# A change to a kernel

A Trainium2 kernel in raw Bass. Each change is traced through the code before it is run; then its result is given, and at the end why.

## The inputs

From the reference program:

~~~python
kernel_name = 'mk_xattn_seq_d1_seqx_r4_12f0f5'
~~~

The reference program's inputs, by name, type and shape:

~~~text
x: float32 [16, 112, 256]
ctx_1024: float32 [16, 375, 256]
mask_BxS_bf0: bool [16, 112]
L0_xattn_sa_wqkv: float32 [256, 768]
L0_xattn_sa_wproj: float32 [256, 256]
L0_xattn_sa_bproj: float32 [256]
L0_xattn_ed_wkv: float32 [256, 512]
L0_xattn_ed_wq: float32 [256, 256]
L0_xattn_ed_wproj: float32 [256, 256]
L0_xattn_ed_bproj: float32 [256]
L0_xattn_ff_w1: float32 [256, 1024]
L0_xattn_ff_b1: float32 [1024]
L0_xattn_ff_w2: float32 [1024, 256]
L0_xattn_ff_b2: float32 [256]
L0_xattn_ln1_g: float32 [256]
L0_xattn_ln1_b: float32 [256]
L0_xattn_ln2_g: float32 [256]
L0_xattn_ln2_b: float32 [256]
L0_xattn_ln3_g: float32 [256]
L0_xattn_ln3_b: float32 [256]
~~~

## The kernel

This version passes the check below. Parts that the changes do not touch are left out, as marked.

~~~python
from contextlib import ExitStack
import concourse.bass as bass
from concourse import mybir
F32 = mybir.dt.float32
F32R = mybir.dt.float32r
BF16 = mybir.dt.bfloat16
U8 = mybir.dt.uint8
U32 = mybir.dt.uint32
ALU = mybir.AluOpType
ACT = mybir.ActivationFunctionType
AX_X = mybir.AxisListType.X
P = 128
H = 16
BG = 4
EPS = 1e-5
MASKED = -1e30
SLOTS = 6
K_PART = (0, 1, 2, 0, 1, 0)
Q_PART = (0, 0, 0, 1, 1, 2)
MISC_BANKS, MAX_BANKS, SCORE_BANKS = 2, 3, 2
PROB_SLOTS = 6
LEAD = 2
MISC_READER = {"xT": "act", "qk1": "dve", "v1": "act", "ff1": "act", "sT": "act", "k2": "dve", "v2": "act", "ff2": "dve",
               "o1": "dve", "o2": "act", "o3": "dve", "xq": "act", "q2": "dve"}
def head_steps(kt):
    return [("load_tgt",), ("stats1",), ("norm1",)] + [("xT", k) for k in range(kt)] + [("split_x",)]
def group_steps(kt):
    nf = 4 * kt
    units = 2 * BG
    def chunks(u):
        return 1 if u < BG else 3
    quarters = [(u, g) for u in range(units) for g in range(4)]
    def maxima(u, g):
        heads = [g] if u < BG else range(4 * g, 4 * g + 4)
        return [[("max", u, i)] for i in heads] + [[("diag", u, g)]]
    def attention(first, last, fill, before_scores):
        qs = [q for q in quarters if first <= q[0] <= last]
        out = [x for q in qs[:LEAD] for part in maxima(*q) for x in part] + before_scores
        for n, (u, g) in enumerate(qs):
            ahead = maxima(*qs[n + LEAD]) if n + LEAD < len(qs) else []
            own = [[("score", u, g, c)] for c in range(chunks(u))]
# ... lines 42 to 49 left out
    def src_T(b):
        return [("sT", b, k) for k in range(kt)] + [("split_s", b)]
    def src_k(b):
        return [("k2", b, m) for m in range(kt)] + [("stack_k2", b)]
    def src_v(b):
        return [("v2", b, c) for c in range(3)]
# ... lines 56 to 102 left out
class Order:
    def __init__(self, steps):
        self.steps = steps
        self.at = {s: i for i, s in enumerate(steps)}
        assert len(self.at) == len(steps)
    def of(self, *kinds):
        return [s for s in self.steps if s[0] in kinds]
def place_before(of_kind, step, size):
    n = of_kind.index(step)
    if n >= size:
        return of_kind[n - size]
    return of_kind[max(m for m in range(len(of_kind)) if m % size == n % size)]
def layer_kernel(nc, x, src, maskT, wqkv, sa_wproj, sa_bproj, ed_wkv, ed_wq, ed_wproj, ed_bproj,
                 ff_w1, ff_b1, ff_w2, ff_b2, g1, b1, g2, b2, g3, b3, out):
    B, T, C = x.shape
    S = src.shape[1]
    KT = C // P
    HD = C // H
    FT = ff_w1.shape[1] // P
    NT = BG * T
    SC = S // 3
    VW = HD + 1
    GH = 4
    SCALE = float(C) ** -0.5
    GROUPS = B // BG
    assert NT <= 512 and SC <= P and SC * 3 == S and GH * T <= 512 and FT == 4 * KT and H * HD == C
    SP2 = S + S % 2
    steps = group_steps(KT)
# ... lines 131 to 140 left out
    LAND = 16 * SLOTS
    K2_PLACE = (0, 1, 2, 0)
    K2_BEFORE = (BG + 3, BG + 1, BG - 1, BG)
    NORMS = {"stats1": (0, BG, T), "norm1": (0, BG, T), "stats_s": (1, 3, SC), "norm_s": (1, 3, SC),
             "stats2": (2, 1, T), "norm2": (2, 1, T)}
    def chunks(u):
        return 1 if u < BG else 3
    with ExitStack() as ctx:
        def sb(name, shape, dt=F32):
            return ctx.enter_context(nc.sbuf_tensor(name, shape, dt))
        def ps(name, shape):
            return ctx.enter_context(nc.psum_tensor(name, shape, F32))
        def sem(name):
            return ctx.enter_context(nc.semaphore(name))
        wqk_hi = sb("wqk_hi", [P, KT, 2 * C], F32R)
        wqk_lo = sb("wqk_lo", [P, KT, 2 * C], F32R)
        wv1 = sb("wv1", [P, KT, C])
        wf1_hi = sb("wf1_hi", [P, KT, FT * P], F32R)
        wf1_lo = sb("wf1_lo", [P, KT, FT * P], F32R)
        wf2 = sb("wf2", [P, FT, C])
        wk2_hi = sb("wk2_hi", [P, KT, C], F32R)
        wk2_lo = sb("wk2_lo", [P, KT, C], F32R)
        wv2 = sb("wv2", [P, KT, C])
        wq2_hi = sb("wq2_hi", [P, KT, C], F32R)
        wq2_lo = sb("wq2_lo", [P, KT, C], F32R)
        wps = sb("wps", [P, KT, C])
        wpe = sb("wpe", [P, KT, C])
        gain = sb("gain", [P, 3, KT])
        offs = sb("offs", [P, 3, KT])
        bias1 = sb("bias1", [P, FT])
        NB = 2 * KT + KT + KT + FT
        bcol = sb("bcol", [P, NB])
        vb = sb("vb", [P, 2, KT])
        sab = sb("sab", [T, C])
        edb = sb("edb", [T, C])
        ident = sb("ident", [P, P])
        identb = sb("identb", [P, T], BF16)
# ... lines 178 to 189 left out
        rem = sb("rem", [P, 2, NT])
        qst = sb("qst", [P, H, NT], BF16)
        k1st = sb("k1st", [P, H, NT], BF16)
        k2flat = [sb(f"k2st{i}", [P, H * S], BF16) for i in range(2)]
        k2st = [f[:, :].rearrange("p (h s) -> p h s", h=H) for f in k2flat] + [k1st]
        v1 = sb("v1", [P, BG, H, VW])
        v2 = [sb(f"v2{i}", [SC, 3, H, VW]) for i in range(2)] + [v1]
# ... lines 197 to 205 left out
        mask8 = sb("mask8", [T, B], U8)
        pad = sb("pad", [T, B])
        padneg = sb("padneg", [T, BG])
        maskt = sb("maskt", [T, BG, T], BF16)
        negm = sb("negm", [T, 2, H])
        diag = sb("diag", [T, 2, H * T], F32R)
        prob = sb("prob", [P, PROB_SLOTS, GH * T])
        ot = sb("ot", [P, GH * T])
        rden = sb("rden", [T, H])
        att = sb("att", [T, H, HD])
        aT = sb("aT", [P, KT, T])
        ostage = sb("ostage", [T, 2, C])
        hflat = hT[:, :, :].rearrange("p f n -> p (f n)")
        vbt = rem[:, :, :].rearrange("p a n -> p (a n)")[:, 0:2 * KT * T].rearrange("p (a k t) -> p a k t", a=2, k=KT)
        edb2 = ostage[:, 0, :]
        pflat = prob[:, :, :].rearrange("p s n -> p (s n)")
        raw_f1 = hflat[:, 0:KT * FT * P].rearrange("p (k n) -> p k n", k=KT)
        raw_qkv = hflat[:, KT * FT * P:KT * FT * P + KT * 3 * C].rearrange("p (k n) -> p k n", k=KT)
        raw_kv = pflat[:, 0:KT * 2 * C].rearrange("p (k n) -> p k n", k=KT)
        raw_q2 = pflat[:, KT * 2 * C:KT * 3 * C].rearrange("p (k n) -> p k n", k=KT)
        misc = [ps(f"misc{i}", [P, 512]) for i in range(MISC_BANKS)]
        mxb = [ps(f"mxb{i}", [P, 512]) for i in range(MAX_BANKS)]
        scb = [ps(f"scb{i}", [P, 512]) for i in range(SCORE_BANKS)]
        pvb = ps("pvb", [P, 512])
        scr_q = nc.dram_tensor("scr_q", (KT, P, 3, NT), BF16).ap()
        scr_k1 = nc.dram_tensor("scr_k1", (KT, P, 3, NT), BF16).ap()
        scr_k2 = [nc.dram_tensor(f"scr_k2{i}", (KT, P, 3, S), BF16).ap() for i in range(2)]
        s_w = sem("weights_landed")
        s_vec = sem("vectors_landed")
        s_const = sem("constants_made")
        s_init = sem("vector_constants_made")
        s_mcol = sem("prologue_matmuls_done")
        s_fold = sem("gain_folded")
        s_fhi = sem("folded_hi_made")
        s_flo = sem("folded_lo_made")
        s_bcol = sem("bias_columns_made")
        s_vbt = sem("value_offsets_spread")
        s_rows = sem("bias_rows_made")
        s_xt = sem("tgt_landed")
        s_tb = sem("residual_landed")
        s_xs = [sem(f"src_landed{i}") for i in range(2)]
        s_pad = sem("pad_terms_made")
        s_mask = sem("mask_tile_made")
        s_bn = sem("row_stats_made")
        s_mv = sem("mean_var_made")
        s_ve = sem("var_plus_eps_made")
        s_rs = sem("rstd_made")
        s_norm = sem("rows_normalised")
        s_res = sem("residual_started")
        s_resb = sem("residual_has_cross_bias")
        s_full = sem("misc_bank_filled")
        s_read = {"act": sem("misc_bank_read_by_act"), "dve": sem("misc_bank_read_by_dve")}
        s_hi = sem("hi_made")
# ... lines 259 to 278 left out
        def signalled(s, by, each=1):
            signals[id(s)] = (by, each)
# ... lines 281 to 312 left out
        def after(eng, R, now, s, step):
            by, each = signals[id(s)]
            k = each * (by.index(step) + 1)
            if isinstance(R, int):
                if step not in head or od.at[step] > od.at[now]:
                    return
                k -= each * sum(t not in head for t in by[:by.index(step)])
                eng.wait_ge(s, each * sum(t not in head for t in by) + k)
            elif od.at[step] > od.at[now]:
                eng.wait_ge(s, R * (each * len(by)) - (each * len(by) - k))
            else:
                eng.wait_ge(s, R * (each * len(by)) + k)
        def count_group_before(eng, sems):
            for s in sems:
                by, each = signals[id(s)]
                n = each * sum(t not in head for t in by)
                if n:
                    eng.sem_inc(s, n)
        def head_done(eng):
            eng.wait_ge(s_lo, len(signals[id(s_lo)][0]))
        def split_of(step):
            kind, m = step[0], step[-1]
            if kind == "qk1" and m < KT:
                return qp[:, m], NT, m, place_before(q_stacks, ("stack_q1",), 1)
            if kind == "qk1":
                return kp[:, m - KT], NT, m, place_before(k_stacks, ("stack_k1",), 1)
            if kind == "q2":
                return qp[:, m], NT, 3 * KT + m, place_before(q_stacks, ("stack_q2",), 1)
            return kp[:, m], S, 2 * KT + m, place_before(k_stacks, ("stack_k2", step[1]), 1)
        def misc_bank(step):
            return misc[miscs.index(step) % MISC_BANKS]
        def wait_misc_free(pe, R, step):
            prev = place_before(miscs, step, MISC_BANKS)
            after(pe, R, step, s_read[MISC_READER[prev[0]]], prev)
        block = ctx.enter_context(nc.Block())
        @block.sync
        def _(sp):
            count_group_before(sp, [s_xt, s_tb, s_scr, s_qst, s_k1st, *s_xs, *s_k2st, *s_out])
            ctx.enter_context(nc.allow_non_contiguous_dma(reason="vectors by model dimension, mask bytes"))
            def w(dst, source):
                sp.dma_start(dst, source.rearrange("(k p) n -> p k n", p=P)).then_inc(s_w, 16)
            def v(dst, source):
                sp.dma_start(dst, source.rearrange("(k p) -> p k", p=P)).then_inc(s_vec, 16)
            def stack(R, s, parts, splits_of, scr, n, dst, part_of, landed, free=None):
                for m in range(KT):
                    after(sp, R, s, s_p3, splits_of[m])
                    sp.dma_start(scr[m, :, :, 0:n], parts[:, m, :, 0:n]).then_inc(s_scr, 16)
                after(sp, R, s, s_scr, s)
                if free is not None:
                    sp.sem_inc(s_step, 1)
                    after(sp, R, s, s_sc, free)
                for slot in range(SLOTS):
                    sp.dma_start(dst[HD * slot:HD * (slot + 1), :, 0:n],
                                 scr[:, :, part_of[slot], 0:n].rearrange("k (h d) t -> d (k h) t", d=HD)).then_inc(landed, 16)
            def transfers(R, s):
                kind = s[0]
                if kind == "load_tgt":
                    after(sp, R, s, s_full, ("xq", BG - 1))
                    b0 = 0 if isinstance(R, int) else (R % GROUPS) * BG
                    sp.dma_start(xn[:, :, :], x[bass.ds(b0, BG), :, :].rearrange("b t c -> t b c")).then_inc(s_xt, 16)
                elif kind == "load_tb":
                    after(sp, R, s, s_read["dve"], ("o3", 2 * BG - 1))
                    sp.dma_start(tb[:, :, :], x[bass.ds(R * BG - BG, BG), :, :].rearrange("b t c -> t b c")).then_inc(s_tb, 16)
                elif kind == "load_src":
                    b = s[1]
                    after(sp, R, s, s_full, ("sT", (b - 2) % BG, KT - 1))
                    sp.dma_start(xs[b % 2][:, :, :], src[bass.ds(R * BG - (BG - b), 1), :, :].rearrange("a (c s) n -> s (a c) n", c=3)).then_inc(s_xs[b % 2], 16)
                elif kind == "stack_q1":
                    stack(R, s, qp, [("qk1", m) for m in range(KT)], scr_q, NT, qst, Q_PART, s_qst)
                elif kind == "stack_k1":
                    stack(R, s, kp, [("qk1", KT + m) for m in range(KT)], scr_k1, NT, k1st, K_PART, s_k1st)
                elif kind == "stack_q2":
                    stack(R, s, qp, [("q2", m) for m in range(KT)], scr_q, NT, qst, Q_PART, s_qst)
                elif kind == "stack_k2":
                    b = s[1]
                    stack(R, s, kp, [("k2", b, m) for m in range(KT)], scr_k2[b % 2], S, k2st[K2_PLACE[b]], K_PART, s_k2st[b],
                          ("score", K2_BEFORE[b], 3, chunks(K2_BEFORE[b]) - 1))
                elif kind == "o3" and s[1] >= BG:
                    b = s[1] - BG
                    after(sp, R, s, s_read["dve"], s)
                    sp.dma_start(out[bass.ds(R * BG - (BG - b), 1), :, :].rearrange("a t c -> t (a c)"), ostage[:, b % 2, :]).then_inc(s_out[b % 2], 16)
            for s in head:
                transfers(0, s)
            w(raw_qkv, wqkv)
            for i, (g, b) in enumerate(((g1, b1), (g2, b2), (g3, b3))):
                v(gain[:, i, :], g)
                v(offs[:, i, :], b)
            v(bias1[:, :], ff_b1)
            sp.dma_start(mask8[:, :].bitcast(U32), maskT).then_inc(s_vec, 16)
            w(raw_kv, ed_wkv)
            w(raw_q2, ed_wq)
            w(raw_f1, ff_w1)
            w(wps[:, :, :], sa_wproj)
            w(wpe[:, :, :], ed_wproj)
            w(wf2[:, :, :], ff_w2)
            for dst, vec in ((sab[:, :], sa_bproj), (edb[:, :], ed_bproj), (edb2, ff_b2)):
                sp.dma_start(dst, vec.rearrange("(a n) -> a n", a=1).broadcast_to([T, C])).then_inc(s_vec, 16)
            head_done(sp)
            with sp.Fori(1, GROUPS + 1) as R:
                for s in steps:
                    transfers(R, s)
            for i in range(2):
                sp.wait_ge(s_out[i], 16 * (B + BG) // 2)
            sp.wait_ge(s_xt, 16 * (GROUPS + 1))
        @block.gpsimd
        def _(pool):
            count_group_before(pool, [s_ve, s_rs, s_dg, s_res, s_resb])
            nc.gpsimd.memset(ident[:, :], 0.0).then_inc(s_const, 1)
            nc.gpsimd.memset(causal[:, :], 0.0).then_inc(s_const, 1)
            nc.gpsimd.memset(mhalf[:, :], -0.5).then_inc(s_const, 1)
            nc.gpsimd.memset(epst[:, :], EPS).then_inc(s_const, 1)
            pool.wait_ge(s_const, 4)
            nc.gpsimd.affine_select(out=ident[:, :], in_=ident[:, :], compare_op=ALU.not_equal, fill=1.0,
                                    base=0, pattern=[[-1, P]], channel_multiplier=1).then_inc(s_const, 1)
            nc.gpsimd.affine_select(out=causal[:, :], in_=causal[:, :], compare_op=ALU.is_ge, fill=MASKED,
                                    base=0, pattern=[[1, T]], channel_multiplier=-1).then_inc(s_const, 1)
            for i in range(2):
                pool.wait_ge(s_const, 6 + i)
                nc.gpsimd.memset(k2flat[i][HD * SLOTS:P, :].bitcast(F32), 0.0).then_inc(s_const, 1)
            pool.wait_ge(s_const, 8)
            def pool_part(R, s):
                kind = s[0]
                if kind in NORMS and kind.startswith("stats"):
                    w, n, rows = NORMS[kind]
                    after(pool, R, s, s_mv, s)
                    nc.gpsimd.tensor_tensor(veps[0:rows, w, 0:n], mv[0:rows, w, 0:n, 1], epst[0:rows, 0:n], ALU.add).then_inc(s_ve, 1)
                    after(pool, R, s, s_ve, s)
                    nc.gpsimd.tensor_tensor(rstd[0:rows, w, 0:n], veps[0:rows, w, 0:n], mhalf[0:rows, 0:n], ALU.pow).then_inc(s_rs, 1)
                elif kind == "norm2":
                    b = s[1]
                    after(pool, R, s, s_norm, s)
                    nc.gpsimd.tensor_tensor(tb[:, b, :], tb[:, b, :], edb[:, :], ALU.add).then_inc(s_resb, 1)
                elif kind == "resid":
                    after(pool, R, s, s_tb, ("load_tb",))
                    nc.gpsimd.tensor_tensor(tb[:, :, :], tb[:, :, :], sab[:, :].unsqueeze(1).broadcast_to([T, BG, C]), ALU.add).then_inc(s_res, 1)
                elif kind == "diag":
                    u, g = s[1:]
                    after(pool, R, s, s_mx, ("max", u, g if u < BG else GH * g + GH - 1))
                    if g == 0:
                        o = (u - 2) % (2 * BG)
                        after(pool, R, s, s_sc, ("score", o, 3, chunks(o) - 1))
                    nc.gpsimd.tensor_tensor(diag[:, u % 2, g * GH * T:(g + 1) * GH * T].rearrange("p (h t) -> p h t", h=GH),
                                            ident[0:T, 0:T].unsqueeze(1).broadcast_to([T, GH, T]),
                                            negm[:, u % 2, g * GH:(g + 1) * GH].unsqueeze(2).broadcast_to([T, GH, T]),
                                            ALU.mult).then_inc(s_dg, 1)
            for s in head:
                pool_part(0, s)
            head_done(pool)
            pool.wait_ge(s_rows, 2)
            with pool.Fori(1, GROUPS + 1) as R:
                for s in steps:
                    pool_part(R, s)
        @block.scalar
        def _(act):
            count_group_before(act, [s_read["act"], s_ex, s_ot, s_p1])
            def act_part(R, s):
                kind = s[0]
                if MISC_READER.get(kind) == "act":
                    after(act, R, s, s_full, s)
                    bank = misc_bank(s)
                if kind == "xT":
                    k = s[1]
                    after(act, R, s, s_lo, ("split_xq",))
                    nc.scalar.activation(xT32[:, k, :], bank[:, 0:NT], ACT.Copy)
                    nc.scalar.activation(xT_hi[:, k, :], bank[:, 0:NT], ACT.Copy).then_inc(s_read["act"], 1)
                elif kind == "xq":
                    b = s[1]
                    after(act, R, s, s_lo, ("split_x",))
                    nc.scalar.activation(xT32[:, :, b * T:(b + 1) * T], bank[:, 0:KT * T].rearrange("p (k t) -> p k t", k=KT), ACT.Copy).then_inc(s_read["act"], 1)
                elif kind == "sT":
                    b, k = s[1:]
                    after(act, R, s, s_lo, ("split_s", (b - 1) % BG))
                    nc.scalar.activation(xsT32[:, k, 0:S], bank[:, 0:S], ACT.Copy)
                    nc.scalar.activation(xsT_hi[:, k, 0:S], bank[:, 0:S], ACT.Copy).then_inc(s_read["act"], 1)
                elif kind == "ff1":
                    m = s[1]
                    nc.scalar.activation(hT[:, m, :], bank[:, 0:NT], ACT.Relu, bias=bcol[:, 4 * KT + m:4 * KT + m + 1]).then_inc(s_read["act"], 1)
                elif kind == "v1":
                    b = s[1]
                    after(act, R, s, s_pv, ("pv", BG + 2, 3))
                    nc.scalar.activation(v1[0:T, b, :, 0:HD], bank[0:T, 0:C].rearrange("p (h d) -> p h d", h=H), ACT.Copy).then_inc(s_read["act"], 1)
                elif kind == "v2":
                    b, c = s[1:]
                    after(act, R, s, s_pv, ("pv", K2_BEFORE[b], 3))
                    nc.scalar.activation(v2[K2_PLACE[b]][0:SC, c, :, 0:HD], bank[0:SC, 0:C].rearrange("p (h d) -> p h d", h=H), ACT.Copy).then_inc(s_read["act"], 1)
                elif kind in ("qk1", "q2", "k2"):
                    parts, n, col, stack = split_of(s)
                    after(act, R, s, s_full, s)
                    after(act, R, s, s_scr, stack)
                    nc.scalar.activation(parts[:, 0, 0:n], misc_bank(s)[:, 0:n], ACT.Identity, bias=bcol[:, col:col + 1]).then_inc(s_p1, 1)
                elif kind == "o2":
                    u = s[1]
                    nc.scalar.activation(aT[:, :, :], bank[:, 0:KT * T].rearrange("p (k t) -> p k t", k=KT), ACT.Copy).then_inc(s_read["act"], 1)
                elif kind == "score":
                    n = scores.index(s)
                    rows = T if s[1] < BG else SC
                    after(act, R, s, s_sc, s)
                    old = place_before(scores, s, PROB_SLOTS)
                    after(act, R, s, s_pv, ("pv", old[1], old[2]))
                    nc.scalar.activation(prob[0:rows, n % PROB_SLOTS, :], scb[n % SCORE_BANKS][0:rows, 0:GH * T], ACT.Exp,
                                         scale=SCALE).then_inc(s_ex, 1)
                elif kind == "ot":
                    u = s[1]
                    after(act, R, s, s_pv, ("pv", u, 3))
                    after(act, R, s, s_full, ("o1", (u - 1) % (2 * BG)))
                    nc.scalar.activation(ot[:, :], pvb[:, 0:GH * T], ACT.Copy).then_inc(s_ot, 1)
            for s in head:
                act_part(0, s)
            head_done(act)
            act.wait_ge(s_rows, 2)
            with act.Fori(1, GROUPS + 1) as R:
                for s in steps:
                    act_part(R, s)
        @block.vector
        def _(dve):
            count_group_before(dve, [s_read["dve"], s_p2, s_p3, s_bn, s_mv, s_norm, s_hi, s_lo, s_mx, s_rd, s_pad, s_mask])
            V = nc.vector
            def row_stats(R, s, row_set):
                w, n, rows = NORMS[s[0]]
                for j in range(n):
                    i = V.bn_stats(stats[0:rows, w, j, :], row_set(j))
                i.then_inc(s_bn, 1)
                after(dve, R, s, s_bn, s)
                dve.sem_inc(s_step_dve, 1)
                for j in range(n):
                    i = V.bn_aggr(mv[0:rows, w, j, :], stats[0:rows, w, j, :])
                i.then_inc(s_mv, 1)
            def normalise(R, s, stats_step, from_set, to_set):
                w, n, rows = NORMS[s[0]]
                after(dve, R, s, s_rs, stats_step)
                for j in range(n):
                    i = V.tensor_scalar(to_set(j), from_set(j), mv[0:rows, w, j, 0:1], rstd[0:rows, w, j:j + 1], ALU.subtract, ALU.mult)
                i.then_inc(s_norm, 1)
            def lo_part(x32, hi, lo):
                V.tensor_tensor(lo, x32, hi.bitcast(F32), ALU.subtract).then_inc(s_lo, 1)
            def split3(R, s, bank, n, bias, parts, r):
                after(dve, R, s, s_p1, s)
                V.scalar_tensor_tensor(r[:, 0:n], bank[:, 0:n], bias, parts[:, 0, 0:n], ALU.add, ALU.subtract).then_inc(s_read["dve"], 1)
                after(dve, R, s, s_read["dve"], s)
                V.tensor_copy(parts[:, 1, 0:n], r[:, 0:n]).then_inc(s_p2, 1)
                after(dve, R, s, s_p2, s)
                V.tensor_tensor(parts[:, 2, 0:n], r[:, 0:n], parts[:, 1, 0:n], ALU.subtract).then_inc(s_p3, 1)
            def dve_part(R, s):
                kind = s[0]
# ... lines 557 to 560 left out
                if kind == "mask":
# ... lines 562 to 564 left out
                    for b in range(BG):
                        i = V.tensor_scalar(maskt[:, b, :], causal[:, :], padneg[:, b:b + 1], None, ALU.add)
                    i.then_inc(s_mask, 1)
                elif kind == "stats1":
# ... lines 569 to 617 left out
                elif kind == "o1":
                    u = s[1]
                    heads = bank[0:T, :].rearrange("p (h x) -> p h x", h=H)
                    V.reciprocal(rden[:, :], heads[:, :, HD]).then_inc(s_rd, 1)
                    after(dve, R, s, s_rd, s)
                    V.tensor_tensor(att[:, :, :], heads[:, :, 0:HD], rden[:, :].unsqueeze(2).broadcast_to([T, H, HD]),
                                    ALU.mult).then_inc(s_read["dve"], 1)
                elif kind == "ff2":
                    b = s[1]
                    after(dve, R, s, s_resb, ("norm2", b))
                    V.tensor_tensor(tb[:, b, :], bank[0:T, 0:C], tb[:, b, :], ALU.add).then_inc(s_read["dve"], 1)
                elif kind == "o3":
                    u = s[1]
                    b = u % BG
                    if u < BG:
                        after(dve, R, s, s_res, ("resid",))
                        V.tensor_tensor(tb[:, b, :], bank[0:T, 0:C], tb[:, b, :], ALU.add).then_inc(s_read["dve"], 1)
                    else:
                        after(dve, R, s, s_read["dve"], ("ff2", b))
                        after(dve, R, s, s_out[b % 2], ("o3", BG + (b - 2) % BG))
                        V.tensor_tensor(ostage[:, b % 2, :], bank[0:T, 0:C], tb[:, b, :], ALU.add).then_inc(s_read["dve"], 1)
            for s in head:
                dve_part(0, s)
            V.memset(ones_t[:, :].bitcast(F32), 1.0).then_inc(s_init, 1)
            V.memset(pvb[:, :], 0.0).then_inc(s_init, 1)
            V.memset(v1[:, :, :, HD:VW], 1.0).then_inc(s_init, 1)
            for i in range(2):
                V.memset(v2[i][:, :, :, HD:VW], 1.0).then_inc(s_init, 1)
            V.memset(qst[HD * SLOTS:P, :, :].bitcast(F32), 0.0).then_inc(s_init, 1)
            V.memset(k1st[HD * SLOTS:P, :, :].bitcast(F32), 0.0).then_inc(s_init, 1)
            V.memset(xsT32[:, :, :], 0.0).then_inc(s_init, 1)
            V.memset(xsT_hi[:, :, :].bitcast(F32), 0.0).then_inc(s_init, 1)
            dve.wait_ge(s_const, 8)
            V.tensor_copy(identb[0:T, :], ident[0:T, 0:T]).then_inc(s_init, 1)
            dve.wait_ge(s_vec, 176)
            dve.wait_ge(s_w, 7 * 16)
            V.tensor_tensor(edb[:, :], edb[:, :], edb2, ALU.add).then_inc(s_init, 1)
            V.tensor_scalar(pad[:, :], mask8[:, :], MASKED, None, ALU.mult).then_inc(s_init, 1)
            for k in range(KT):
                V.tensor_scalar(wv1[:, k, :], raw_qkv[:, k, 2 * C:3 * C], gain[:, 0, k:k + 1], None, ALU.mult).then_inc(s_init, 1)
                V.tensor_scalar(wv2[:, k, :], raw_kv[:, k, C:2 * C], gain[:, 1, k:k + 1], None, ALU.mult).then_inc(s_init, 1)
            dve.wait_ge(s_mcol, 1)
            folds = ((raw_qkv[:, :, 0:2 * C], 0, wqk_hi, wqk_lo), (raw_kv[:, :, 0:C], 1, wk2_hi, wk2_lo),
                     (raw_q2, 1, wq2_hi, wq2_lo), (raw_f1, 2, wf1_hi, wf1_lo))
            for n, (raw, i, hi, lo) in enumerate(folds):
                for k in range(KT):
                    V.tensor_scalar(raw[:, k, :], raw[:, k, :], gain[:, i, k:k + 1], None, ALU.mult).then_inc(s_fold, 1)
                dve.wait_ge(s_fold, KT * (n + 1))
                V.tensor_copy(hi[:, :, :], raw).then_inc(s_fhi, 1)
                dve.wait_ge(s_fhi, n + 1)
                V.tensor_tensor(lo[:, :, :], raw, hi[:, :, :].bitcast(F32), ALU.subtract).then_inc(s_flo, 1)
            V.tensor_copy(bcol[:, 0:4 * KT], misc[0][:, 0:4 * KT]).then_inc(s_bcol, 1)
            V.tensor_tensor(bcol[:, 4 * KT:NB], misc[0][:, 4 * KT:NB], bias1[:, :], ALU.add).then_inc(s_bcol, 1)
            V.tensor_copy(vb[:, :, :], misc[0][:, NB:NB + 2 * KT].rearrange("p (a k) -> p a k", a=2)).then_inc(s_bcol, 1)
            dve.wait_ge(s_bcol, 3)
            V.tensor_copy(vbt[:, :, :, :], vb[:, :, :].unsqueeze(3).broadcast_to([P, 2, KT, T])).then_inc(s_vbt, 1)
            dve.wait_ge(s_mcol, 2)
            dve.wait_ge(s_init, 12)
            V.tensor_tensor(sab[:, :], misc[1][0:T, 0:C], sab[:, :], ALU.add).then_inc(s_rows, 1)
            V.tensor_tensor(edb[:, :], misc[1][0:T, C:2 * C], edb[:, :], ALU.add).then_inc(s_rows, 1)
            with dve.Fori(1, GROUPS + 1) as R:
                for s in steps:
                    dve_part(R, s)
        @block.tensor
        def _(pe):
            count_group_before(pe, [s_full, s_mxf, s_sc, s_pv])
            M = nc.tensor.matmul
            def three_pass(dst, w_hi, w_lo, x_hi, x_lo):
                for k in range(KT):
                    M(dst, w_hi[:, k], x_hi[:, k], start=(k == 0), stop=False)
                    M(dst, w_hi[:, k], x_lo[:, k], start=False, stop=False)
                    mm = M(dst, w_lo[:, k], x_hi[:, k], start=False, stop=(k == KT - 1))
                return mm
            def plain(dst, xx, w):
                for k in range(KT):
                    mm = M(dst, xx[:, k], w[:, k], start=(k == 0), stop=(k == KT - 1))
                return mm
            def pe_part(R, s):
# ... lines 696 to 705 left out
                elif kind == "qk1":
                    m = s[1]
                    after(pe, R, s, s_lo, ("split_x",))
                    c = slice(m * P, (m + 1) * P)
                    three_pass(bank[:, 0:NT], wqk_hi[:, :, c], wqk_lo[:, :, c], xT_hi, xT_lo).then_inc(s_full, 1)
                elif kind == "v1":
                    b = s[1]
                    after(pe, R, s, s_read["act"], ("xT", KT - 1))
                    plain(bank[0:T, 0:C], xT32[:, :, b * T:(b + 1) * T], wv1).then_inc(s_full, 1)
                elif kind == "ff1":
                    m = s[1]
                    c = slice(m * P, (m + 1) * P)
                    three_pass(bank[:, 0:NT], wf1_hi[:, :, c], wf1_lo[:, :, c], xT_hi, xT_lo).then_inc(s_full, 1)
                elif kind == "sT":
                    b, k = s[1:]
# ... lines 721 to 724 left out
                elif kind == "k2":
                    b, m = s[1:]
                    after(pe, R, s, s_lo, ("split_s", b))
                    c = slice(m * P, (m + 1) * P)
                    three_pass(bank[:, 0:SP2], wk2_hi[:, :, c], wk2_lo[:, :, c], xsT_hi, xsT_lo).then_inc(s_full, 1)
                elif kind == "v2":
                    b, c = s[1:]
                    after(pe, R, s, s_read["act"], ("sT", b, KT - 1))
                    plain(bank[0:SC, 0:C], xsT32[:, :, c * SC:(c + 1) * SC], wv2).then_inc(s_full, 1)
                elif kind == "xq":
                    b = s[1]
# ... lines 736 to 739 left out
                elif kind == "q2":
                    m = s[1]
                    after(pe, R, s, s_lo, ("split_xq",))
                    c = slice(m * P, (m + 1) * P)
                    three_pass(bank[:, 0:NT], wq2_hi[:, :, c], wq2_lo[:, :, c], xT_hi, xT_lo).then_inc(s_full, 1)
                elif kind == "max":
                    u, i = s[1:]
# ... lines 747 to 756 left out
                    if u < BG:
                        M(mx[0:T, 0:GH * T].rearrange("p (h s) -> p h s", h=GH), maskt[:, b, :],
                          identb[0:T, :].unsqueeze(1).broadcast_to([T, GH, T]), start=True, stop=False)
                        for j in range(GH):
                            h = i * GH + j
                            mm = M(mx[0:T, j * T:(j + 1) * T], qst[:, h, b * T:(b + 1) * T], k1st[:, h, b * T:(b + 1) * T],
                                   start=False, stop=(j == GH - 1))
                    else:
                        mm = M(mx[0:T, 0:S], qst[:, i, b * T:(b + 1) * T], k2st[K2_PLACE[b]][:, i, 0:S], start=True, stop=True)
                    mm.then_inc(s_mxf, 1)
                elif kind == "score":
# ... lines 768 to 774 left out
                    if u < BG:
                        M(sc[0:T, 0:GH * T].rearrange("p (h t) -> p h t", h=GH), identb[0:T, :],
                          maskt[:, b, :].unsqueeze(1).broadcast_to([T, GH, T]), start=False, stop=False)
                    for j in range(GH):
                        h = g * GH + j
                        ks = k1st[:, h, b * T:(b + 1) * T] if u < BG else k2st[K2_PLACE[b]][:, h, c * SC:(c + 1) * SC]
                        mm = M(sc[0:rows, j * T:(j + 1) * T], ks, qst[:, h, b * T:(b + 1) * T], start=False, stop=(j == GH - 1))
                    mm.then_inc(s_sc, 1)
                elif kind == "pv":
# ... lines 784 to 802 left out
                        mm = nc.tensor.transpose(bank[0:T, g * P:(g + 1) * P], ot[:, g * T:(g + 1) * T], ident[:, :])
                    mm.then_inc(s_full, 1)
                elif kind == "o2":
                    u = s[1]
                    after(pe, R, s, s_read["dve"], ("o1", u))
                    for k in range(KT):
                        mm = nc.tensor.transpose(bank[:, k * T:(k + 1) * T], att[:, :, :].rearrange("p h d -> p (h d)")[:, k * P:(k + 1) * P], ident[0:T, 0:T])
                    mm.then_inc(s_full, 1)
                elif kind == "ff2":
                    b = s[1]
                    after(pe, R, s, s_read["act"], ("ff1", FT - 1))
                    for f in range(FT):
                        mm = M(bank[0:T, 0:C], hT[:, f, b * T:(b + 1) * T], wf2[:, f, :], start=(f == 0), stop=(f == FT - 1))
                    mm.then_inc(s_full, 1)
                elif kind == "o3":
                    u = s[1]
                    after(pe, R, s, s_read["act"], ("o2", u))
                    for k in range(KT):
                        mm = M(bank[0:T, 0:C], aT[:, k, :], (wps, wpe)[u // BG][:, k, :], start=(k == 0), stop=(k == KT - 1))
                    mm.then_inc(s_full, 1)
            pe.wait_ge(s_const, 8)
            for s in head:
                pe_part(0, s)
            head_done(pe)
            pe.wait_ge(s_vec, 176)
            pe.wait_ge(s_w, 7 * 16)
            pe.wait_ge(s_init, 12)
            cols = [(raw_qkv, m * P, 0) for m in range(2 * KT)] + [(raw_kv, m * P, 1) for m in range(KT)]
            cols += [(raw_q2, m * P, 1) for m in range(KT)] + [(raw_f1, m * P, 2) for m in range(FT)]
            cols += [(raw_qkv, 2 * C + m * P, 0) for m in range(KT)] + [(raw_kv, C + m * P, 1) for m in range(KT)]
            for n, (raw, c0, i) in enumerate(cols):
                for k in range(KT):
                    mm = M(misc[0][:, n:n + 1], raw[:, k, c0:c0 + P], offs[:, i, k:k + 1], start=(k == 0), stop=(k == KT - 1))
            mm.then_inc(s_mcol, 1)
            pe.wait_ge(s_vbt, 1)
            for a, w in ((0, wps), (1, wpe)):
                for k in range(KT):
                    mm = M(misc[1][0:T, a * C:(a + 1) * C], vbt[:, a, k, :], w[:, k, :], start=(k == 0), stop=(k == KT - 1))
            mm.then_inc(s_mcol, 1)
            pe.wait_ge(s_rows, 2)
            with pe.Fori(1, GROUPS + 1) as R:
                for s in steps:
                    pe_part(R, s)
_WEIGHTS = ["sa_wqkv", "sa_wproj", "sa_bproj", "ed_wkv", "ed_wq", "ed_wproj", "ed_bproj", "ff_w1", "ff_b1", "ff_w2", "ff_b2",
            "ln1_g", "ln1_b", "ln2_g", "ln2_b", "ln3_g", "ln3_b"]
def kernel(**inputs):
    import numpy as _np
    import concourse.bacc as _bacc
    from concourse import mybir as _mybir
    from concourse.bass_utils import run_bass_kernel_spmd as _run
    maskT = _np.ascontiguousarray(_np.asarray(inputs["mask_BxS_bf0"]).T).view(_np.uint32)
    given = [("x", inputs["x"]), ("ctx", inputs["ctx_1024"]), ("maskT", maskT)]
    given += [(n, inputs["L0_xattn_" + n]) for n in _WEIGHTS]
    nc = _bacc.Bacc("TRN2", target_bir_lowering=False, num_devices=1)
    arrays, args = {}, []
    for name, a in given:
        a = _np.ascontiguousarray(a)
        arrays[f"in_{name}"] = a
        args.append(nc.dram_tensor(f"in_{name}", a.shape, _mybir.dt.from_np(a.dtype), kind="ExternalInput").ap())
    args.append(nc.dram_tensor("out_0", inputs["x"].shape, _mybir.dt.float32, kind="ExternalOutput").ap())
# ... lines 863 to 865 left out
~~~

## The check

Each version is built for the chip and then run in the instruction-level simulator with its race detector on. The run must end, and the outputs must be finite and agree with the reference within bounds. A version can fail by a data race, a semaphore race, a deadlock, NaN or inf, wrong values, a read of memory that it has not written, or a refusal by the build. The simulator fills memory that was never written with NaN and refuses most reads of bytes that still belong to an earlier tile.

## Change 1, to the kernel above

~~~diff
--- before.py
+++ after.py
@@ -223,6 +223,8 @@
         raw_qkv = hflat[:, KT * FT * P:KT * FT * P + KT * 3 * C].rearrange("p (k n) -> p k n", k=KT)
         raw_kv = pflat[:, 0:KT * 2 * C].rearrange("p (k n) -> p k n", k=KT)
         raw_q2 = pflat[:, KT * 2 * C:KT * 3 * C].rearrange("p (k n) -> p k n", k=KT)
+        FOLDS = ((raw_qkv[:, :, 0:2 * C], 0, wqk_hi, wqk_lo), (raw_kv[:, :, 0:C], 1, wk2_hi, wk2_lo),
+                 (raw_q2, 1, wq2_hi, wq2_lo), (raw_f1, 2, wf1_hi, wf1_lo))
         misc = [ps(f"misc{i}", [P, 512]) for i in range(MISC_BANKS)]
         mxb = [ps(f"mxb{i}", [P, 512]) for i in range(MAX_BANKS)]
         scb = [ps(f"scb{i}", [P, 512]) for i in range(SCORE_BANKS)]
@@ -230,12 +232,14 @@
         scr_q = nc.dram_tensor("scr_q", (KT, P, 3, NT), BF16).ap()
         scr_k1 = nc.dram_tensor("scr_k1", (KT, P, 3, NT), BF16).ap()
         scr_k2 = [nc.dram_tensor(f"scr_k2{i}", (KT, P, 3, S), BF16).ap() for i in range(2)]
-        s_w = sem("weights_landed")
+        s_w = [sem(f"{w}_landed") for w in ("wqkv", "wkv", "wq2", "wff1")]
+        s_wp = sem("output_projections_landed")
+        s_wf2 = sem("wff2_landed")
+        s_rowvec = sem("row_biases_landed")
         s_vec = sem("vectors_landed")
         s_const = sem("constants_made")
         s_init = sem("vector_constants_made")
         s_mcol = sem("prologue_matmuls_done")
-        s_fold = sem("gain_folded")
         s_fhi = sem("folded_hi_made")
         s_flo = sem("folded_lo_made")
         s_bcol = sem("bias_columns_made")
@@ -349,8 +353,8 @@
         def _(sp):
             count_group_before(sp, [s_xt, s_tb, s_scr, s_qst, s_k1st, *s_xs, *s_k2st, *s_out])
             ctx.enter_context(nc.allow_non_contiguous_dma(reason="vectors by model dimension, mask bytes"))
-            def w(dst, source):
-                sp.dma_start(dst, source.rearrange("(k p) n -> p k n", p=P)).then_inc(s_w, 16)
+            def w(dst, source, landed):
+                sp.dma_start(dst, source.rearrange("(k p) n -> p k n", p=P)).then_inc(landed, 16)
             def v(dst, source):
                 sp.dma_start(dst, source.rearrange("(k p) -> p k", p=P)).then_inc(s_vec, 16)
             def stack(R, s, parts, splits_of, scr, n, dst, part_of, landed, free=None):
@@ -393,20 +397,20 @@
                     sp.dma_start(out[bass.ds(R * BG - (BG - b), 1), :, :].rearrange("a t c -> t (a c)"), ostage[:, b % 2, :]).then_inc(s_out[b % 2], 16)
             for s in head:
                 transfers(0, s)
-            w(raw_qkv, wqkv)
+            w(raw_qkv, wqkv, s_w[0])
             for i, (g, b) in enumerate(((g1, b1), (g2, b2), (g3, b3))):
                 v(gain[:, i, :], g)
                 v(offs[:, i, :], b)
             v(bias1[:, :], ff_b1)
             sp.dma_start(mask8[:, :].bitcast(U32), maskT).then_inc(s_vec, 16)
-            w(raw_kv, ed_wkv)
-            w(raw_q2, ed_wq)
-            w(raw_f1, ff_w1)
-            w(wps[:, :, :], sa_wproj)
-            w(wpe[:, :, :], ed_wproj)
-            w(wf2[:, :, :], ff_w2)
+            w(raw_kv, ed_wkv, s_w[1])
+            w(raw_q2, ed_wq, s_w[2])
+            w(raw_f1, ff_w1, s_w[3])
+            w(wps[:, :, :], sa_wproj, s_wp)
+            w(wpe[:, :, :], ed_wproj, s_wp)
             for dst, vec in ((sab[:, :], sa_bproj), (edb[:, :], ed_bproj), (edb2, ff_b2)):
-                sp.dma_start(dst, vec.rearrange("(a n) -> a n", a=1).broadcast_to([T, C])).then_inc(s_vec, 16)
+                sp.dma_start(dst, vec.rearrange("(a n) -> a n", a=1).broadcast_to([T, C])).then_inc(s_rowvec, 16)
+            w(wf2[:, :, :], ff_w2, s_wf2)
             head_done(sp)
             with sp.Fori(1, GROUPS + 1) as R:
                 for s in steps:
@@ -518,6 +522,14 @@
                     nc.scalar.activation(ot[:, :], pvb[:, 0:GH * T], ACT.Copy).then_inc(s_ot, 1)
             for s in head:
                 act_part(0, s)
+            act.wait_ge(s_vec, 128)
+            for (raw, i, hi, lo), w_landed in zip(FOLDS, s_w):
+                act.wait_ge(w_landed, 16)
+                for k in range(KT):
+                    nc.scalar.activation(hi[:, k, :], raw[:, k, :], ACT.Copy, scale=gain[:, i, k:k + 1]).then_inc(s_fhi, 1)
+            for k in range(KT):
+                nc.scalar.activation(wv1[:, k, :], raw_qkv[:, k, 2 * C:3 * C], ACT.Copy, scale=gain[:, 0, k:k + 1]).then_inc(s_fhi, 1)
+                nc.scalar.activation(wv2[:, k, :], raw_kv[:, k, C:2 * C], ACT.Copy, scale=gain[:, 1, k:k + 1]).then_inc(s_fhi, 1)
             head_done(act)
             act.wait_ge(s_rows, 2)
             with act.Fori(1, GROUPS + 1) as R:
@@ -636,43 +648,37 @@
                         after(dve, R, s, s_read["dve"], ("ff2", b))
                         after(dve, R, s, s_out[b % 2], ("o3", BG + (b - 2) % BG))
                         V.tensor_tensor(ostage[:, b % 2, :], bank[0:T, 0:C], tb[:, b, :], ALU.add).then_inc(s_read["dve"], 1)
+            V.memset(qst[HD * SLOTS:P, :, :].bitcast(F32), 0.0).then_inc(s_init, 1)
             for s in head:
                 dve_part(0, s)
+            V.memset(k1st[HD * SLOTS:P, :, :].bitcast(F32), 0.0).then_inc(s_init, 1)
             V.memset(ones_t[:, :].bitcast(F32), 1.0).then_inc(s_init, 1)
             V.memset(pvb[:, :], 0.0).then_inc(s_init, 1)
             V.memset(v1[:, :, :, HD:VW], 1.0).then_inc(s_init, 1)
             for i in range(2):
                 V.memset(v2[i][:, :, :, HD:VW], 1.0).then_inc(s_init, 1)
-            V.memset(qst[HD * SLOTS:P, :, :].bitcast(F32), 0.0).then_inc(s_init, 1)
-            V.memset(k1st[HD * SLOTS:P, :, :].bitcast(F32), 0.0).then_inc(s_init, 1)
             V.memset(xsT32[:, :, :], 0.0).then_inc(s_init, 1)
             V.memset(xsT_hi[:, :, :].bitcast(F32), 0.0).then_inc(s_init, 1)
-            dve.wait_ge(s_const, 8)
+            dve.wait_ge(s_const, 6)
             V.tensor_copy(identb[0:T, :], ident[0:T, 0:T]).then_inc(s_init, 1)
-            dve.wait_ge(s_vec, 176)
-            dve.wait_ge(s_w, 7 * 16)
-            V.tensor_tensor(edb[:, :], edb[:, :], edb2, ALU.add).then_inc(s_init, 1)
+            dve.wait_ge(s_vec, 128)
+            n = 0
+            for raw, i, hi, lo in FOLDS:
+                for k in range(KT):
+                    n += 1
+                    dve.wait_ge(s_fhi, n)
+                    V.scalar_tensor_tensor(lo[:, k, :], raw[:, k, :], gain[:, i, k:k + 1], hi[:, k, :].bitcast(F32), ALU.mult, ALU.subtract).then_inc(s_flo, 1)
             V.tensor_scalar(pad[:, :], mask8[:, :], MASKED, None, ALU.mult).then_inc(s_init, 1)
-            for k in range(KT):
-                V.tensor_scalar(wv1[:, k, :], raw_qkv[:, k, 2 * C:3 * C], gain[:, 0, k:k + 1], None, ALU.mult).then_inc(s_init, 1)
-                V.tensor_scalar(wv2[:, k, :], raw_kv[:, k, C:2 * C], gain[:, 1, k:k + 1], None, ALU.mult).then_inc(s_init, 1)
             dve.wait_ge(s_mcol, 1)
-            folds = ((raw_qkv[:, :, 0:2 * C], 0, wqk_hi, wqk_lo), (raw_kv[:, :, 0:C], 1, wk2_hi, wk2_lo),
-                     (raw_q2, 1, wq2_hi, wq2_lo), (raw_f1, 2, wf1_hi, wf1_lo))
-            for n, (raw, i, hi, lo) in enumerate(folds):
-                for k in range(KT):
-                    V.tensor_scalar(raw[:, k, :], raw[:, k, :], gain[:, i, k:k + 1], None, ALU.mult).then_inc(s_fold, 1)
-                dve.wait_ge(s_fold, KT * (n + 1))
-                V.tensor_copy(hi[:, :, :], raw).then_inc(s_fhi, 1)
-                dve.wait_ge(s_fhi, n + 1)
-                V.tensor_tensor(lo[:, :, :], raw, hi[:, :, :].bitcast(F32), ALU.subtract).then_inc(s_flo, 1)
             V.tensor_copy(bcol[:, 0:4 * KT], misc[0][:, 0:4 * KT]).then_inc(s_bcol, 1)
             V.tensor_tensor(bcol[:, 4 * KT:NB], misc[0][:, 4 * KT:NB], bias1[:, :], ALU.add).then_inc(s_bcol, 1)
             V.tensor_copy(vb[:, :, :], misc[0][:, NB:NB + 2 * KT].rearrange("p (a k) -> p a k", a=2)).then_inc(s_bcol, 1)
             dve.wait_ge(s_bcol, 3)
             V.tensor_copy(vbt[:, :, :, :], vb[:, :, :].unsqueeze(3).broadcast_to([P, 2, KT, T])).then_inc(s_vbt, 1)
+            dve.wait_ge(s_rowvec, 48)
+            V.tensor_tensor(edb[:, :], edb[:, :], edb2, ALU.add).then_inc(s_init, 1)
             dve.wait_ge(s_mcol, 2)
-            dve.wait_ge(s_init, 12)
+            dve.wait_ge(s_init, 11)
             V.tensor_tensor(sab[:, :], misc[1][0:T, 0:C], sab[:, :], ALU.add).then_inc(s_rows, 1)
             V.tensor_tensor(edb[:, :], misc[1][0:T, C:2 * C], edb[:, :], ALU.add).then_inc(s_rows, 1)
             with dve.Fori(1, GROUPS + 1) as R:
@@ -820,13 +826,13 @@
                     for k in range(KT):
                         mm = M(bank[0:T, 0:C], aT[:, k, :], (wps, wpe)[u // BG][:, k, :], start=(k == 0), stop=(k == KT - 1))
                     mm.then_inc(s_full, 1)
-            pe.wait_ge(s_const, 8)
+            pe.wait_ge(s_const, 6)
             for s in head:
                 pe_part(0, s)
             head_done(pe)
-            pe.wait_ge(s_vec, 176)
-            pe.wait_ge(s_w, 7 * 16)
-            pe.wait_ge(s_init, 12)
+            pe.wait_ge(s_vec, 128)
+            for w_landed in s_w:
+                pe.wait_ge(w_landed, 16)
             cols = [(raw_qkv, m * P, 0) for m in range(2 * KT)] + [(raw_kv, m * P, 1) for m in range(KT)]
             cols += [(raw_q2, m * P, 1) for m in range(KT)] + [(raw_f1, m * P, 2) for m in range(FT)]
             cols += [(raw_qkv, 2 * C + m * P, 0) for m in range(KT)] + [(raw_kv, C + m * P, 1) for m in range(KT)]
@@ -835,10 +841,14 @@
                     mm = M(misc[0][:, n:n + 1], raw[:, k, c0:c0 + P], offs[:, i, k:k + 1], start=(k == 0), stop=(k == KT - 1))
             mm.then_inc(s_mcol, 1)
             pe.wait_ge(s_vbt, 1)
+            pe.wait_ge(s_wp, 32)
             for a, w in ((0, wps), (1, wpe)):
                 for k in range(KT):
                     mm = M(misc[1][0:T, a * C:(a + 1) * C], vbt[:, a, k, :], w[:, k, :], start=(k == 0), stop=(k == KT - 1))
             mm.then_inc(s_mcol, 1)
+            pe.wait_ge(s_fhi, 6 * KT)
+            pe.wait_ge(s_wf2, 16)
+            pe.wait_ge(s_const, 8)
             pe.wait_ge(s_rows, 2)
             with pe.Fori(1, GROUPS + 1) as R:
                 for s in steps:
~~~

### Trace

1. The diff in its order.
   - `FOLDS` names four folds over `raw_qkv`, `raw_kv`, `raw_q2`, `raw_f1` and their hi and lo tiles.
   - `s_w` becomes four semaphores. `s_wp`, `s_wf2`, `s_rowvec` are added and `s_fold` goes.
   - SP: each weight DMA names its semaphore; the row biases count on `s_rowvec`; `wf2` loads last.
   - ACT: folds hi, `wv1`, `wv2` with a gain scale, counted on `s_fhi`.
   - DVE: memsets move, `lo` is made by `scalar_tensor_tensor`, `raw` is no longer rewritten, the `edb` + `edb2` add moves below `vbt`, and `s_init` is waited to 11 instead of 12.
   - PE: waits on `s_const` 6, `s_vec` 128, the four `s_w`, later `s_wp` 32, `s_fhi` 6·KT, `s_wf2` 16, `s_const` 8; its `s_init` wait goes.

2. DMA counts. `v` runs 3·2 times, plus `bias1`, plus `mask8`: 8 DMAs, 128 on `s_vec`. Three row biases give 48 on `s_rowvec`. Two projections give 32 on `s_wp`. Every wait asks for the full total, so no partial completion of 16 engines can satisfy one. The Trainium skill on DMA says only the full count means the data landed; the new waits obey that.

3. ACT folds. Does ACT read landed bytes? `act.wait_ge(s_vec, 128)` covers `gain`, and `act.wait_ge(w_landed, 16)` covers each `raw`. After all four loops `raw_qkv` and `raw_kv` are also landed for `wv1` and `wv2`. Increments: 4·KT from hi, then 2·KT, total 6·KT, which is PE's wait. Scale as a `[P, 1]` operand is an input the Trainium skill on ScalarE gives to ACTIVATE; the function is Copy and no bias pointer is passed. SBUF to SBUF is legal for the engine.

4. DVE lo. First trip: n = 1, waits `s_fhi` 1, reads `hi[:, 0]` of wqk. Last fold trip: n = 4·KT, `wf1_hi[:, KT-1]`. ACT writes fold-major, k inside, the same order as DVE reads. The n-th completion is therefore the n-th slice. Landing of `raw` reaches DVE through ACT's wait and `s_fhi`. Value: `raw*gain - hi`, the same quantity as before without rewriting `raw`. `pe` column matmuls and both engines now only read `raw`, so removing the wait on `s_mcol` before the folds opens no write-after-read.

5. Does reuse of `raw` memory remain ordered? `hT` overlays `raw_f1` and `raw_qkv`, `prob` overlays `raw_kv` and `raw_q2`. ACT writes `hT` in `ff1` and `prob` in `score` after `s_full` and `s_sc` from PE, and PE enters its loop only after `s_fhi` 6·KT and `s_rows` 2. DVE's lo reads precede its `s_rows` increments on a FIFO engine. PE's own column reads precede `s_mcol`, which DVE waits for. Closed by `pe.wait_ge(s_fhi, 6 * KT)` and `pe.wait_ge(s_rows, 2)`.

6. Removed PE wait `s_init` 12. PE reads `qst` padding, `identb`, `pvb`, `v1` ones only in the loop; those DVE writes are before the `s_rows` operations, which complete after them. ACT likewise waits `s_rows` 2 before writing `xsT32`. `ident` is made by `s_const` 6; the two `k2flat` memsets are covered by PE's later wait of 8.

7. Output projections: PE waits `s_wp` 32 before reading `wps` and `wpe`. `wf2` is first read in `ff2`, behind `s_wf2` 16. `sab` and `edb` are read by DVE behind `s_rowvec` 48. No DMA in these hunks leaves its reader unguarded.

8. Cycle check. DVE waits `s_mcol` 1, whose PE columns need only weights, vectors and `head_done`. PE's second set needs `s_vbt`, which DVE gives before waiting `s_mcol` 2. ACT's folds need only DMAs. No cycle forms among the printed lines.

9. `s_init`, counted in the new order: `qst` 1, `k1st` 2, `ones_t` 3, `pvb` 4, `v1` 5, `v2` 6 and 7, `xsT32` 8, `xsT_hi` 9, `identb` 10, `pad` 11, `edb` add 12. Before the change `edb` was 11 and `pad` 12, with the `wv1` and `wv2` increments beyond, so the wait for 12 covered both.

10. What does `dve.wait_ge(s_init, 11)` order now? It is met when `pad` completes. The add `V.tensor_tensor(edb[:, :], edb[:, :], edb2, ALU.add).then_inc(s_init, 1)` is the twelfth increment and may still be in flight. Two lines later `V.tensor_tensor(edb[:, :], misc[1][0:T, C:2 * C], edb[:, :], ALU.add)` reads and rewrites `edb`.

11. Could another wait order that pair? `dve.wait_ge(s_mcol, 2)` comes from PE, which waited `s_vbt` (incremented by the instruction before the `edb` add), `s_wp`, and nothing of the `edb` add. `s_rowvec` precedes the add. Between the two stands only the `sab` add, whose `s_rows` increment DVE does not wait for. So no semaphore carries the add's completion to its reader.

12. Does DVE queue order serve instead? The Trainium skill on VectorE states that the DRAIN does not make a same-engine read-after-write safe and that a semaphore is treated as needed. It also measured that one intervening DVE op removes the stale read on silicon, and the `sab` add is such an op. Values may therefore come out right, but that is a measurement and not a declared ordering. The kernel waits on its own engine for such dependences printed here, among them `s_p2` in `split3`, `s_rd` in `o1`, `s_bcol` before `vbt`. A detector that goes by semaphores sees an unordered write and read of `edb`.

13. Part of `dve_part` and `pe_part` is left out; neither is needed for the straight-line prologue, apart from the head steps, whose printed semaphores do not include `s_init`.

14. Weighing. The folds, the split weight semaphores and the overlays close by waits. One fault remains and it holds on every schedule: the `edb` sum is read under a count that stops one short of it. The forecast is a race report on `edb` in the prologue, before the loop. The residual doubt is whether the detector accepts same-queue order with an operation between.

Verdict before the run: it fails with a data race (chance of passing: 20 in 100).

### Result

The version failed with a data race.

~~~text
RaceCondition: Single-core race (core 0)
READ(edb) without proper synchronization with prior op WRITE(edb) which is DVE instruction #37, but this READ is only synchronized with DVE instructions through #36.
Prior Instruction I-1445 : DVE TensorTensor wait:S[row_biases_landed]>=48 out=[dt.float32@edb_set:[[256, 112], [1, 256]]] in=[dt.float32@edb_set:[[256, 112], [1, 256]], dt.float32@ostage_set:[[512, 112], [1, 256]]] op=AluOpType.add  update:S[vector_constants_made]++1
Current Instruction I-1449 : DVE TensorTensor out=[dt.float32@edb_set:[[256, 112], [1, 256]]] in=[dt.float32@misc1_set+256:[[512, 112], [1, 256]], dt.float32@edb_set:[[256, 112], [1, 256]]] op=AluOpType.add  update:S[bias_rows_made]++1
~~~

## Trying a fix

Step 10 found this fault. I-1445 is the `edb` + `edb2` add, DVE instruction #37 and twelfth increment of `vector_constants_made`; `dve.wait_ge(s_init, 11)` synchronises I-1449, the `misc1` add reading `edb`, only through #36. The wait must count to 12.

~~~diff
--- before.py
+++ after.py
@@ -679,5 +679,5 @@
             V.tensor_tensor(edb[:, :], edb[:, :], edb2, ALU.add).then_inc(s_init, 1)
             dve.wait_ge(s_mcol, 2)
-            dve.wait_ge(s_init, 11)
+            dve.wait_ge(s_init, 12)
             V.tensor_tensor(sab[:, :], misc[1][0:T, 0:C], sab[:, :], ALU.add).then_inc(s_rows, 1)
             V.tensor_tensor(edb[:, :], misc[1][0:T, C:2 * C], edb[:, :], ALU.add).then_inc(s_rows, 1)
~~~

Twelve increments of `s_init` are printed and all are issued before this wait, so a wait for 12 is reachable and includes the `edb` add before either row-bias add. That add itself depends only on `s_rowvec` reaching 48, so no cycle appears. The other new waits match their totals. The remaining risk is a second ordering fault hidden behind this report, for instance in a left-out head or loop step; the printed prologue shows none. Chance of passing: 88 in 100.

The patched version passed the check.

The run confirms the forecast and shows no second fault; the patched version was not run on a chip. The patch cures the missing order and gives up no part of the change but the wait's count of 11. It holds the `sab` add too, so the wait could stand below it. The text before the patch is false where it says that `dve.wait_ge(s_init, 11)` synchronises I-1449 through #36. That wait reaches only `pad`, #32 if the numbers follow the printed DVE instructions. #36 is then the `vbt` copy just before the `edb` + `edb2` add, and it is reached through `s_vbt`, on which PE waits before it gives `s_mcol` 2. The forecast's "depends only on `s_rowvec`" omits earlier waits on the DVE queue, among them `s_mcol` 1 and `s_bcol` 3. Its "match their totals" fails for `s_const`, 6 of 8, and for DVE's waits on `s_fhi`, 1 to 4·KT of 6·KT; these waits need only the earlier increments.

## Why change 1 failed

The deciding rule, that queue order alone does not order a same-engine read after a write, comes from the message and the Trainium skill on VectorE. Before the change the `edb` + `edb2` add stood ahead of `pad` in the count, so the same wait for 12 covered both.

Harm on a chip is unclear: that page also measured that one intervening DVE op removes the stale read, and the `sab` add stands between. The failing version was not run on a chip.

The trace in hindsight. The forecast before the first run was right, and by the real cause. Steps 9 to 11 decided it.

Step 10's "Two lines later" holds counted from the wait; counted from the `edb` add, the reading line is the fourth after it. Step 8 is false in "ACT's folds need only DMAs": `act_part(0, s)` for the head stands in front, and its `xT` waits for `s_full` from PE. Its "need only weights, vectors and `head_done`" also omits `pe.wait_ge(s_const, 6)`. Step 6 is false where it says that PE reads `pvb`: that is a PSUM tensor, which PE only writes, and its printed reader is ACT in `ot`, behind ACT's own wait for `s_rows` 2.

The failing run settles step 14's doubt: the checker does not accept queue order with one operation between. Step 13 rightly set the left-out lines aside: the patched version passed with them untouched.

To carry over. When increments of a shared counting semaphore are reordered or removed, recount them in issue order and check that each wait reaches the number of the producer it protects, unless another wait already orders that pair. On VectorE this includes a producer and consumer on the same queue.
